# A change to a kernel

A Trainium2 kernel in raw Bass. Each change is traced through the code before it is run; then its result is given, and at the end why.

## The inputs

From the reference program:

~~~python
kernel_name = 'mk_vit_tower_d1_tok_img768_r4_afa6cb'
~~~

The reference program's inputs, by name, type and shape:

~~~text
x: float32 [8, 3, 128, 128]
L0_tok_ln_gamma: float32 [3840]
L0_tok_ln_beta: float32 [3840]
L0_tok_w: float32 [3840, 192]
L0_tok_b: float32 [192]
L0_attn_qkv_w: float32 [576, 192]
L0_attn_qkv_b: float32 [576]
L0_attn_out_w: float32 [192, 192]
L0_attn_out_b: float32 [192]
L0_ffn_router_w: float32 [8, 192]
L0_ffn_w1: float32 [8, 192, 768]
L0_ffn_b1: float32 [8, 768]
L0_ffn_w2: float32 [8, 768, 192]
L0_ffn_b2: float32 [8, 192]
~~~

## The kernel

This version passes the check below. Parts that the changes do not touch are left out, as marked.

~~~python
from contextlib import ExitStack
import concourse.bass as bass
from concourse import mybir
F32 = mybir.dt.float32
F32R = mybir.dt.float32r
U32 = mybir.dt.uint32
ALU = mybir.AluOpType
ACT = mybir.ActivationFunctionType
AX_X = mybir.AxisListType.X
P = 128
PATCH = 16
LN_EPS = 1e-5
HEADS = 12
STRIDE = 8
NEG = -1e30
def vit_tower(nc, x, tok_gamma, tok_beta, tok_w, tok_b, qkv_w, qkv_b, out_w, out_b,
              router_w, w1, b1, w2, b2, out):
    B, C, IMG, _ = x.shape
    D = tok_w.shape[1]
    E, _, F = w1.shape
    GRID = IMG // PATCH
    S = GRID * GRID
    T = B * S
    TT = T // P
    HD = D // HEADS
    NK = S // STRIDE
    SHIFTS = 5
    FEAT = SHIFTS * C * PATCH * PATCH
    QR = PATCH // 2
    REM = D - P
    FC = F // P
    SPAN = 3 * D + D + E
    OUT0, ROUT0 = 3 * D, 4 * D
    WROWS = 96
    HALO = 112
    NX = 8
# ... lines 37 to 40 left out
    with ExitStack() as ctx:
        def sb(name, shape, dt=F32):
            return ctx.enter_context(nc.sbuf_tensor(name, shape, dt))
        def sem(name):
            return ctx.enter_context(nc.semaphore(name))
        ps = ctx.enter_context(nc.psum_tensor("ps", [P, 8, 512], F32))
# ... lines 47 to 50 left out
        ident = band[:, BAND0:BAND0 + P]
        ones_f = sb("ones_f", [P, P])
# ... lines 53 to 66 left out
        img = early[:, 0:C * QR * IMG].rearrange("p (c q w) -> p c q w", c=C, q=QR)
        halo_g = early[:, C * QR * IMG:].rearrange("p (k w r) -> p k w r", k=2, w=GRID)
        gb_nat = sb("gb_nat", [P, 2, 3, SHIFTS * C])
        gb = sb("gb", [P, 2, SHIFTS, 3 * C])
        gb_halo = sb("gb_halo", [P, 2, 2])
        shifted = sb("shifted", [P, SHIFTS * 2 * C * D])
        wsh = shifted[:, :].rearrange("p (s h n) -> p s h n", s=SHIFTS, h=2)
        merge = sb("merge", [P, (2 * C + 4) * D])
        w_sum = merge[:, 0:2 * C * D].rearrange("p (h c n) -> p h c n", h=2, c=C)
        w_halo = merge[:, 2 * C * D:(2 * C + 2) * D].rearrange("p (k n) -> p k n", k=2)
        wm_halo = merge[:, (2 * C + 2) * D:].rearrange("p (k n) -> p k n", k=2)
        big_r = sb("big_r", [P, 2 * NX * T], F32R)
        xh = big_r[:, 0:NX * T].rearrange("p (k t) -> p k t", k=NX)
        xl = big_r[:, NX * T:].rearrange("p (k t) -> p k t", k=NX)
        sq = sb("sq", [P, 3, 2, T])
# ... lines 82 to 85 left out
        wsplit = [sb(f"wsplit{i}", [P, 3 * F + FC * 2 * D], F32R) for i in range(2)]
# ... lines 87 to 92 left out
        bias_row = sb("bias_row", [P, D])
        tokb_row = sb("tokb_row", [P, D])
        qkvb_row = sb("qkvb_row", [P, 3 * D])
        outb_row = sb("outb_row", [P, D])
        st4 = sb("st4", [P, 6, TT])
        h_raw = sb("h", [P, TT * D])
        h = h_raw[:, :].rearrange("p (t d) -> p t d", t=TT)
# ... lines 100 to 105 stand in the diff
        wat = sb("wat", [P, 3, SPAN], F32R)
        b1raw = sb("b1raw", [E * FC, P])
        b1t = sb("b1t", [P, E * FC])
        b2sb = sb("b2sb", [E, D])
# ... lines 110 to 115 left out
        n1 = n2 = norm[:, :].rearrange("p (t n) -> p t n", t=TT)
        tiles = [a.rearrange("p (w q x) -> p w q x", w=GRID, q=QR)
# ... lines 118 to 120 left out
        kv = shifted[:, 0:TT * 4 * D].rearrange("p (t s n) -> p t s n", t=TT, s=2)
        vbd = shifted[:, TT * 4 * D:TT * 4 * D + B * D].rearrange("p (b n) -> p b n", b=B)
        qtok = shifted[:, TT * 4 * D + B * D:TT * 4 * D + B * D + TT * D].rearrange("p (t n) -> p t n", t=TT)
        G, TG = 2, 2 * P
# ... lines 125 to 127 left out
        part_sum = [a.rearrange("p (r t n) -> p r t n", r=2, t=2) for a in (halo[:, 4 * D:8 * D], raw[:, 8 * D:12 * D])]
# ... lines 129 to 133 left out
        NS = NK + 2
        sc = sb("sc", [P, TT, NS, HEADS])
        pr = sb("pr", [P, TT, NS, HEADS])
# ... lines 137 to 158 left out
        d_img, d_gb, d_halo_w = sem("d_img"), sem("d_gb"), sem("d_halo_w")
        d_wsh = [[sem(f"d_wsh{half}_{s}") for s in range(SHIFTS)] for half in range(2)]
        d_bqk, c_edge, c_pick, s_wdup = sem("d_bqk"), sem("c_edge"), sem("c_pick"), sem("s_wdup")
        d_rows, d_small = sem("d_rows"), sem("d_small")
        d_stage = [sem("d_stage0"), sem("d_stage1")]
        d_out = sem("d_out")
        c_halo0, c_gath0, c_pool, c_band, c_shiftm, c_ones, c_mask = (
            sem(n) for n in ("c_halo0", "c_gath0", "c_pool", "c_band", "c_shiftm", "c_ones", "c_mask"))
        s_gbps, s_gb, s_m, s_gather = sem("s_gbps"), sem("s_gb"), sem("s_m"), sem("s_gather")
        s_xt, s_xhi, s_xlo, s_xsq, s_sqsum = (sem(n) for n in ("s_xt", "s_xhi", "s_xlo", "s_xsq", "s_sqsum"))
        s_ht, s_hcopy, s_hedge, s_hhi, s_hlo, s_hsq = (
            sem(n) for n in ("s_ht", "s_hcopy", "s_hedge", "s_hhi", "s_hlo", "s_hsq"))
        s_merge, s_whi, s_wlo = sem("s_merge"), sem("s_whi"), sem("s_wlo")
        s_watps, s_wathi, s_watlo = sem("s_watps"), sem("s_wathi"), sem("s_watlo")
        s_beta, s_emb, s_sumsq = sem("s_beta"), sem("s_emb"), sem("s_sumsq")
# ... lines 174 to 180 stand in the diff
        s_tok, s_kvsb = sem("s_tok"), sem("s_kvsb")
        s_kb, s_prod, s_near, s_sps, s_sc, s_mx, s_sub, s_exp = (
            sem(n) for n in ("s_kb", "s_prod", "s_near", "s_sps", "s_sc", "s_mx", "s_sub", "s_exp"))
        s_rden, s_ptps, s_pt, s_pv, s_pvn, s_o = (
            sem(n) for n in ("s_rden", "s_ptps", "s_pt", "s_pv", "s_pvn", "s_o"))
        s_ao = sem("s_ao")
        s_at, s_ahi, s_alo, s_op, s_h2 = (sem(n) for n in ("s_at", "s_ahi", "s_alo", "s_op", "s_h2"))
        s_n2t, s_n2hi, s_n2lo = sem("s_n2t"), sem("s_n2hi"), sem("s_n2lo")
        s_rt, s_gmax, s_gsub, s_gexp, s_gtop, s_gidx, s_goh, s_gden, s_gate = (
            sem(n) for n in ("s_rt", "s_gmax", "s_gsub", "s_gexp", "s_gtop", "s_gidx", "s_goh", "s_gden", "s_gate"))
        s_gtps, s_gt, s_b2, s_acc0 = sem("s_gtps"), sem("s_gt"), sem("s_b2"), sem("s_acc0")
        s_mm1, s_gelu, s_ghi, s_glo, s_mm2 = (sem(n) for n in ("s_mm1", "s_gelu", "s_ghi", "s_glo", "s_mm2"))
        s_w1hi, s_w2hi, s_w1lo, s_w2lo = (sem(n) for n in ("s_w1hi", "s_w2hi", "s_w1lo", "s_w2lo"))
        s_acc = sem("s_acc")
        s_rl, s_rlsb = sem("s_rl"), sem("s_rlsb")
# ... lines 196 to 207 stand in the diff
        PTB, PVB, ATB, OB, N2B = (6, 2), (0, 1), (3, 4), (5, 6), (0, 1)
        LAG = 3
        HPB = [0, 1, 2, 3]
        GTB = HPB[(2 * FC - LAG - 1) % 4]
        AB = [4, 5, 6, 7]
        WGROUPS = [(0, 0, 4, 0), (1, 0, 4, 0), (0, 4, 4, 384), (1, 4, 4, 384)]
        XGROUPS = 2 * C
        def gather_halo(eng, k):
            px = img.rearrange("p c q (w x) -> p w c q x", x=PATCH)
            g = nc.vector
            q_edge = QR - 1 if k == 0 else 0
            g.tensor_copy(halo_g[:, k, 1:GRID, 0:3 * QR].rearrange("p w (c q) -> p w c q", c=C),
                          px[:, 0:GRID - 1, :, :, PATCH - 1]).then_inc(s_gather, 1)
            g.tensor_copy(halo_g[:, k, 0:GRID - 1, 3 * QR:6 * QR].rearrange("p w (c q) -> p w c q", c=C),
                          px[:, 1:GRID, :, :, 0]).then_inc(s_gather, 1)
            g.tensor_copy(halo_g[:, k, :, 64:HALO].rearrange("p w (c x) -> p w c x", c=C),
# ... lines 224 to 230 stand in the diff
            nc.gpsimd.tensor_tensor(ws[:, W1L:W1L + F], st[:, 0:F], ws[:, W1H:W1H + F].bitcast(F32),
                                    ALU.subtract).then_inc(s_w1m, 1)
            pool.wait_ge(s_w1m, e + 1)
            pool.wait_ge(s_w1hi, e * 2 + 2)
            nc.gpsimd.tensor_tensor(ws[REM:P, W1R:W1R + F], st[REM:P, F:2 * F],
                                    ws[REM:P, W1R:W1R + F].bitcast(F32), ALU.subtract).then_inc(s_w1lo, 1)
            pool.wait_ge(s_w1lo, e + 1)
            pool.wait_ge(s_w2hi, e * 2 + 2)
            w2v = ws[:, W2S:].rearrange("p (c n) -> p c n", c=FC)
            nc.gpsimd.tensor_tensor(w2v[:, :, 0:D], st[:, 2 * F:].rearrange("p (c n) -> p c n", c=FC),
                                    w2v[:, :, D:].bitcast(F32), ALU.subtract).then_inc(s_w2lo, 1)
        def copy(o, a):
            return nc.scalar.activation(o, a, ACT.Copy)
        def split_high(slot, part):
            st, ws = staged[slot], wsplit[slot]
            if part < 2:
                to = (W1H, W1R)[part]
                copy(ws[:, to:to + F], st[:, part * F:(part + 1) * F]).then_inc(s_w1hi, 1)
            else:
                c = slice((part - 2) * FC // 2, (part - 1) * FC // 2)
                copy(ws[:, W2S:].rearrange("p (c n) -> p c n", c=FC)[:, c, D:],
                     st[:, 2 * F:].rearrange("p (c n) -> p c n", c=FC)[:, c]).then_inc(s_w2hi, 1)
# ... lines 253 to 266 left out
        SMALL_DMAS, BQK_DMAS = 4, 5
        def triple(dst, x_of, w_of, x_stationary):
            order = ((0, 0), (0, 1), (1, 0), (2, 2), (3, 2)) if x_stationary else \
                ((0, 0), (1, 0), (0, 1), (2, 2), (3, 2))
            for n, (a, b) in enumerate(order):
                lhs, rhs = (x_of(a), w_of(b)) if x_stationary else (w_of(b), x_of(a))
                mm = nc.tensor.matmul(dst, lhs, rhs, start=(n == 0), stop=(n == 4))
# ... lines 274 to 284 left out
        STAGE_DMAS = 4
        @block.sync
        def _(sp):
# ... lines 288 to 293 left out
            for half in range(2):
                for s in range(SHIFTS):
                    lo = half * P + OFF[s]
                    first, last = max(0, lo), min(2 * P, lo + P)
# ... lines 298 to 324 left out
        def _(pool):
# ... lines 326 to 377 left out
            then(nc.gpsimd.tensor_tensor(tri_p[:], tri[:],
                                         group8[:, :].unsqueeze(1).broadcast_to([P, NK, 8]), ALU.mult))
# ... lines 380 to 386 left out
            for c in range(1, C):
                pool.wait_ge(s_xsq, 2 * c + 2)
                for half in range(2):
                    if c > 1:
                        pool.wait_ge(s_sqsum, 2 * (c - 2) + half + 1)
                    nc.gpsimd.tensor_tensor(sq[:, 0, half], sq[:, 0, half], sq[:, c, half],
                                            ALU.add).then_inc(s_sqsum, 1)
# ... lines 394 to 399 stand in the diff
                                        neg_half[:, 0:2], ALU.pow).then_inc(s_rs, 1)
            pool.wait_ge(c_ones, 4)
            for g in range(G):
                ts = slice(2 * g, 2 * g + 2)
                pool.wait_ge(s_stat, g + 1)
                nc.gpsimd.tensor_tensor(st4[:, 5, ts], st4[:, 4, ts], neg_half[:, ts], ALU.pow).then_inc(s_pow, 1)
                if g == 0:
                    rstd(0, 0)
            rstd(0, 1)
            pool.wait_ge(d_rows, 16 * 3)
            for t in range(TT):
                pool.wait_ge(s_kvsb, 3 * t + 3)
# ... lines 412 to 422 stand in the diff
            with pool.Fori(1, E // 2) as i:
                for slot in range(2):
                    split_low(pool, i * 2 + slot, slot)
        @block.scalar
        def _(act):
            gv = tok_gamma.rearrange("(h p k) -> p h k", h=2, k=SHIFTS * C)
            bv = tok_beta.rearrange("(h p k) -> p h k", h=2, k=SHIFTS * C)
            act.dma_start(gb_nat[:, :, 0, :], gv).then_inc(d_gb, 16)
            act.dma_start(gb_nat[:, :, 1, :], bv).then_inc(d_gb, 16)
            act.wait_ge(d_img, 16 * B)
            retile(copy, 1)
            for g in range(XGROUPS):
# ... lines 435 to 441 stand in the diff
                        dst = sq[:, c]
                    dst = dst.rearrange("p k (r w) -> p k r w", w=GRID)[:, :, :, 4 * wh:4 * wh + 4]
                    nc.scalar.activation(dst, src, ACT.Copy if out_t is xh else ACT.Square).then_inc(s_done, 1)
            for k in range(2):
                for wh in range(2):
                    act.wait_ge(s_ht, 2 * k + wh + 1)
                    src = ps[:, HB[2 * k + wh], :].rearrange("p (w b y h) -> p h b y w", w=4, b=B, h=2)
                    dst = x_halo[:, k].rearrange("p (b y w) -> p b y w", b=B, y=GRID)[:, :, :, 4 * wh:4 * wh + 4]
                    copy(dst[0:64], src[0:64, k]).then_inc(s_hcopy, 1)
                    to, of = ((1, 0), (0, 1))[k]
                    rows = GRID - 1
                    copy(dst[64:HALO, :, to:to + rows], src[64:HALO, 1 - k, :, of:of + rows]).then_inc(s_hcopy, 1)
            act.wait_ge(s_hcopy, 8)
# ... lines 455 to 479 stand in the diff
                     ps[:, banks[g], :].rearrange("p (k t) -> p k t", k=2)).then_inc(done, 1)
            def transposed_q(g):
                cols = slice(g * TG, (g + 1) * TG)
                act.wait_ge(s_qt, g + 1)
                nc.scalar.activation(qt[:, 0, cols], ps[:, QB, 0:TG], ACT.Identity, bias=bqk[:, 0:1]).then_inc(s_qtsb, 1)
                nc.scalar.activation(qt[0:REM, 1, cols], ps[0:REM, QB, TG:2 * TG], ACT.Identity,
                                     bias=bqk[0:REM, 1:2]).then_inc(s_qtsb, 1)
            def token_major(t):
                b0 = 3 * (t % 2)
                act.wait_ge(s_tok, t + 1)
                copy(kv[:, t, 0], ps[:, b0, 0:2 * D]).then_inc(s_kvsb, 1)
                copy(kv[:, t, 1], ps[:, b0 + 1, 0:2 * D]).then_inc(s_kvsb, 1)
                copy(qtok[:, t], ps[:, b0 + 2, 0:D]).then_inc(s_kvsb, 1)
# ... lines 493 to 508 left out
            nc.scalar.activation(kts[0:REM, 1], ps[0:REM, KB, S:2 * S], ACT.Identity,
                                 bias=bqk[0:REM, 3:4]).then_inc(s_ktsb, 1)
# ... lines 511 to 525 left out
            def pair(i, last):
                for j in range(2 * FC):
                    k, f, slot = i * (2 * FC) + j, j % FC, j // FC
                    act.wait_ge(s_mm1, k + 1)
                    nc.scalar.activation(gf[:, j % NG], ps[:, HPB[j % 4], :], ACT.Gelu,
                                         bias=b1t[:, bass.ds(k, 1)]).then_inc(s_gelu, 1)
# ... lines 532 to 543 left out
        def _(pe):
# ... lines 545 to 550 left out
            dst = ps[:, 0, 0:2 * (SHIFTS - 1) * 9].rearrange("p (h s k) -> p s h k", h=2, s=SHIFTS - 1)
            for s, m in enumerate((from_right[:], from_left[:])):
                nc.tensor.matmul(dst[:, s].rearrange("p h (k c) -> p h k c", c=C), m,
                                 gb_nat[:, :, :, (s + 1) * C:(s + 2) * C], start=True, stop=True)
            for s, half, mats in ((2, 0, ((1, PATCH - P), (0, PATCH))), (2, 1, ((1, PATCH),)),
                                  (3, 0, ((0, -PATCH),)), (3, 1, ((0, P - PATCH), (1, -PATCH)))):
                for n, (of, by) in enumerate(mats):
# ... lines 558 to 566 stand in the diff
                                             tiles[c][:, wx].rearrange("p q x -> p (q x)"), ident)
                mm.then_inc(s_xt, 1)
            pe.wait_ge(c_pick, 4)
            dst = ps[0:HALO, 0, GBH0:GBH0 + 4]
            for c in range(C):
                left = PICK0 - QR * c
                right = left - C * QR
                nc.tensor.matmul(dst, pick_left[:, left:left + HALO], gb_nat[:, :, 0:2, C + c],
                                 start=(c == 0), stop=False)
                nc.tensor.matmul(dst, pick_right[:, right:right + HALO], gb_nat[:, :, 0:2, 2 * C + c],
                                 start=False, stop=False)
            for c in range(C):
                above = BAND0 - 64 - PATCH * c
                nc.tensor.matmul(dst[:, 0:2], band[0:PATCH, above:above + HALO], gb_nat[0:PATCH, 0, 0:2, 3 * C + c],
                                 start=False, stop=False)
            for c in range(C):
                below = PICK0 - 64 - PATCH * c
                mm = nc.tensor.matmul(dst[:, 2:4], pick_last[:, below:below + HALO], gb_nat[:, 1, 0:2, 4 * C + c],
                                      start=False, stop=(c == C - 1))
            mm.then_inc(s_gbps, 1)
            pe.wait_ge(s_gather, 2 * GATHERS)
            for n in range(4):
                k, wh = n // 2, n % 2
                pe.wait_ge(s_xsq, n + 1)
                pe.wait_ge(s_xlo, n + 1)
# ... lines 592 to 605 stand in the diff
                tok = slice(t * P, (t + 1) * P)
                nc.tensor.matmul(ps[:, EMB0 + t, 0:LMH], xh[rows(ch), ch, tok], wlmh[rows(ch), ch, :],
                                 start=(ch == 0), stop=False)
                return nc.tensor.matmul(ps[:, EMB0 + t, D:LMH], xl[rows(ch), ch, tok], wlmh[rows(ch), ch, D:],
                                        start=False, stop=(ch == NX - 1))
            def weight_sums(ch):
# ... lines 612 to 618 stand in the diff
            pe.wait_ge(s_m, 4)
            pe.wait_ge(s_wlo, 1)
            for ch in range(C):
# ... lines 622 to 633 stand in the diff
                for n in range(3):
                    lhs = sq[:, 0, n, tok] if n < 2 else sq_halo[0:HALO, 0, tok]
                    rhs = mcol[:, n, :] if n < 2 else ones_f[0:HALO, 0:2]
# ... lines 637 to 655 stand in the diff
            for ch in range(C, NX):
                mm = weight_sums(ch)
            mm.then_inc(s_emb, 1)
            for g in range(G):
                for t in (2 * g, 2 * g + 1):
# ... lines 661 to 666 stand in the diff
                    pe.wait_ge(ready, count(t))
                    for r in range(2):
                        mm = nc.tensor.transpose(ps[:, banks[g], r * TG + n * P:r * TG + (n + 1) * P],
                                                 src[:, t, r * P:(r + 1) * P], ident)
                mm.then_inc(done, 1)
            pe.wait_ge(s_watlo, 4)
            pe.wait_ge(s_wathi, 5)
            def nx(cols):
                return lambda a: nt[:, a, cols]
            def wx_(cols):
                return lambda b: wat[:, b, cols]
            def transposed_q(g):
                cols = slice(NT0 + g * TG, NT0 + (g + 1) * TG)
                triple(ps[:, QB, 0:TG], nx(cols), wx_(slice(0, P)), False)
                triple(ps[:, QB, TG:2 * TG], nx(cols), wx_(slice(P, 2 * P)), False).then_inc(s_qt, 1)
            def token_major(t):
# ... lines 683 to 686 left out
                before = slice(NT0 + t * P - 1, NT0 + (t + 1) * P - 1)
# ... lines 688 to 711 left out
            for b in range(B):
                tok = slice(b * S, (b + 1) * S)
                rows = slice(b % 2 * S, (b % 2 + 1) * S)
# ... lines 715 to 717 left out
                mm = nc.tensor.matmul(ps[rows, SB, c0 + 64:c0 + 96], qt[0:REM, 1, tok],
# ... lines 719 to 721 left out
            for n in range(TT):
# ... lines 723 to 725 left out
                for b in (2 * n, 2 * n + 1):
                    mm = nc.tensor.matmul(ps[0:WROWS, VB[n], (b % 2) * D:(b % 2 + 1) * D],
# ... lines 728 to 730 left out
            for g in range(G):
                pe.wait_ge(s_exp, g + 1)
                for n in range(2):
                    mm = nc.tensor.transpose(ps[0:WROWS, PTB[g], n * P:(n + 1) * P],
# ... lines 735 to 743 left out
            for g in range(G):
# ... lines 745 to 747 left out
                for n in range(2):
                    tok = slice((2 * g + n) * P, (2 * g + n + 1) * P)
                    mm = triple(ps[:, OB[g], n * D:(n + 1) * D], lambda a: aot[:, a, tok],
# ... lines 751 to 782 left out
            for t in range(TT):
                mm = nc.tensor.transpose(ps[:, 7, t * E:(t + 1) * E], lgt[:, t * P:(t + 1) * P], ident[0:E, 0:E])
# ... lines 785 to 791 left out
            def steps(i, last):
                for j in range(2 * FC):
# ... lines 794 to 801 left out
                    if last and j == 2 * FC - LAG - 1:
                        pe.wait_ge(s_gate, 1)
                        for t in range(TT):
                            mm = nc.tensor.transpose(ps[0:E, HPB[j % 4], t * P:(t + 1) * P], gates[:, t], ident)
                        mm.then_inc(s_gtps, 1)
                    if last and j == 2 * FC - LAG:
# ... lines 808 to 812 left out
        @block.vector
        def _(dve):
            def tt(o, a, b, op):
                return nc.vector.tensor_tensor(o, a, b, op)
# ... lines 817 to 822 stand in the diff
            nc.vector.tensor_copy(gb[:, :, 0].rearrange("p h (k c) -> p h k c", c=C),
                                  gb_nat[:, :, :, 0:C]).then_inc(s_gb, 1)
            dve.wait_ge(s_gb, 2)
            nc.vector.tensor_reduce(mcol[:], gb[:, :, :, 6:8].rearrange("p h s k -> p h k s"), AX_X,
                                    ALU.add).then_inc(s_m, 1)
            dve.wait_ge(s_m, 1)
            nc.vector.tensor_copy(wlmh[:, 0:2 * C, D:D + 2].rearrange("p (h c) k -> p h c k", h=2),
                                  mcol[:, :, :].unsqueeze(2).broadcast_to([P, 2, C, 2])).then_inc(s_m, 1)
            dve.wait_ge(c_ones, 4)
# ... lines 832 to 841 stand in the diff
            nc.vector.memset(halo_rows[:, 0, :, 0], 0.0).then_inc(s_hedge, 1)
            nc.vector.memset(halo_rows[:, 1, :, GRID - 1], 0.0).then_inc(s_hedge, 1)
# ... lines 844 to 855 stand in the diff
                                  ps[0:HALO, 0, GBH0:GBH0 + 4]).then_inc(s_gb, 1)
            for half in range(2):
                for s in range(SHIFTS):
                    dve.wait_ge(d_wsh[half][s], 16)
                    for c in range(C):
                        src = wsh[:, s, half, c * D:(c + 1) * D]
                        dst = w_sum[:, half, c]
                        gam = gb[:, half, s, c:c + 1]
                        if s == 0:
                            ins = nc.vector.tensor_scalar(dst, src, gam, None, ALU.mult)
                        else:
                            dve.wait_ge(s_merge, half * C * SHIFTS + (s - 1) * C + c + 1)
                            ins = nc.vector.scalar_tensor_tensor(out=dst, in0=src, scalar=gam, in1=dst,
                                                                 op0=ALU.mult, op1=ALU.add)
                        ins.then_inc(s_merge, 1)
                if half == 1:
# ... lines 872 to 877 left out
                tt(wlmh[:, ch, 0:D], w_sum[:, half], wlmh[:, ch, HIGH0:].bitcast(F32),
                   ALU.subtract).then_inc(s_wlo, 1)
                if half == 0:
                    dve.wait_ge(s_hhi, 1)
                    tt(xl[0:HALO, 2 * C:NX], x_halo[0:HALO], xh[0:HALO, 2 * C:NX].bitcast(F32),
                       ALU.subtract).then_inc(s_hlo, 1)
            dve.wait_ge(s_whi, 3)
            ch = slice(2 * C, NX)
            tt(wlmh[0:HALO, ch, 0:D], wm_halo[0:HALO], wlmh[0:HALO, ch, HIGH0:].bitcast(F32),
               ALU.subtract).then_inc(s_wlo, 1)
            n_chain = [0]
            def link(ins):
                n_chain[0] += 1
                ins.then_inc(s_dve, 1)
                dve.wait_ge(s_dve, n_chain[0])
# ... lines 893 to 912 stand in the diff
                link(nc.vector.tensor_scalar(st4[:, 0, ts].unsqueeze(2), ps[:, EMB0 + 2 * g:EMB0 + 2 * g + 2, D:D + 1],
                                             -1.0 / FEAT, None, ALU.mult))
# ... lines 915 to 931 stand in the diff
            def statistics(which, g, src, ready, count):
                for t in (2 * g, 2 * g + 1):
                    dve.wait_ge(ready, count(t))
                    nc.vector.bn_stats(bn[:, which, t], src[:, t]).then_inc(s_bn, 1)
# ... lines 936 to 939 left out
                nc.vector.tensor_scalar(ve[:, which, 2 * g:2 * g + 2].unsqueeze(2), mv[:, which, 2 * g:2 * g + 2, 1:2],
                                        LN_EPS, None, ALU.add).then_inc(s_ve, 1)
            def normalised(which, g, src, dst):
                dve.wait_ge(s_rs, which * G + g + 1)
                for t in (2 * g, 2 * g + 1):
                    for o, a, n in ((0, 0, D), (D, P, REM)):
                        nc.vector.tensor_scalar(dst[:, t, o:o + n], src[:, t, a:a + n], mv[:, which, t, 0:1],
                                                rs[:, which, t:t + 1], ALU.subtract, ALU.mult).then_inc(s_n, 1)
            def low_parts(g, hi_ready, banks, dst, done):
                dve.wait_ge(hi_ready, g + 1)
                cols = slice(g * TG, (g + 1) * TG)
# ... lines 951 to 961 stand in the diff
            low_parts(1, s_nhi, NTB, nt[:, :, NT0:], s_nlo)
            def near_scores(t):
                dve.wait_ge(s_kvsb, 3 * t + 3)
                tt(qb[:, t], qtok[:, t], qkvb_row[:, 0:D], ALU.add).then_inc(s_qb, 1)
# ... lines 966 to 968 left out
                tt(prod[:, r], kb[:, t], qb[:, t].unsqueeze(1).broadcast_to([P, 2, D]),
                   ALU.mult).then_inc(s_prod, 1)
                dve.wait_ge(s_prod, t + 1)
                nc.vector.tensor_reduce(sc[:, t, NK:],
                                        prod[:, r].rearrange("p s (g d) -> p s g d", d=HD), AX_X,
                                        ALU.add).then_inc(s_near, 1)
# ... lines 975 to 987 left out
            def scores(g):
                ts = slice(2 * g, 2 * g + 2)
# ... lines 990 to 992 left out
                tt(sc[:, ts, 0:NK], ps[:, SB, g * 2 * HEADS * NK:(g + 1) * 2 * HEADS * NK]
                   .rearrange("p (t g j) -> p t j g", t=2, j=NK), m4[:, :, 0:NK], ALU.add).then_inc(s_sc, 1)
                tt(sc[:, ts, NK:], sc[:, ts, NK:], m4[:, :, NK:], ALU.add).then_inc(s_sc, 1)
                dve.wait_ge(s_sc, 2 * g + 2)
                nc.vector.tensor_reduce(mx[:, ts], sc[:, ts].rearrange("p t s g -> p t g s"), AX_X,
                                        ALU.max).then_inc(s_mx, 1)
                dve.wait_ge(s_mx, g + 1)
                tt(sc[:, ts], sc[:, ts], mx[:, ts].unsqueeze(2).broadcast_to([P, 2, NS, HEADS]),
                   ALU.subtract).then_inc(s_sub, 1)
            def near_values(g):
                ts = slice(2 * g, 2 * g + 2)
                acc_g = part_sum[g]
# ... lines 1005 to 1024 stand in the diff
                dve.wait_ge(s_rden, g + 1)
                link(tt(acc_g[:, 0].rearrange("p t (g d) -> p t g d", d=HD),
                        acc_g[:, 1].rearrange("p t (g d) -> p t g d", d=HD),
                        rden[:, ts].unsqueeze(3).broadcast_to([P, 2, HEADS, HD]), ALU.mult))
                bias_v = qkvb_row[:, 2 * D:].unsqueeze(1).broadcast_to([P, 2, D])
                tt(ao[:, ts, 0:D], acc_g[:, 0], bias_v, ALU.add)
                tt(ao[:, ts, D:], acc_g[:, 0, :, P:D], bias_v[:, :, P:D], ALU.add).then_inc(s_ao, 1)
            near_scores(0)
            key_blocks()
            near_scores(1)
            scores(0)
            v_blocks(0)
            near_scores(2)
# ... lines 1038 to 1046 stand in the diff
            outputs(1)
            def residual(g):
                dve.wait_ge(s_hb, 1)
                dve.wait_ge(s_op, g + 1)
                ts = slice(2 * g, 2 * g + 2)
                tt(h2[:, ts], hb[:, ts], ps[:, OB[g], 0:2 * D].rearrange("p (t n) -> p t n", t=2),
                   ALU.add).then_inc(s_h2, 1)
# ... lines 1054 to 1056 left out
            normalised(1, 0, h2, n2)
            residual(1)
            low_parts(0, s_n2hi, N2B, n2t, s_n2lo)
            normalised(1, 1, h2, n2)
# ... lines 1061 to 1139 left out
~~~

## The check

Each version is built for the chip and then run in the instruction-level simulator with its race detector on. The run must end, and the outputs must be finite and agree with the reference within bounds. A version can fail by a data race, a semaphore race, a deadlock, NaN or inf, wrong values, a read of memory that it has not written, or a refusal by the build. The simulator fills memory that was never written with NaN and refuses most reads of bytes that still belong to an earlier tile.

## Change 1, to the kernel above

~~~diff
--- before.py
+++ after.py
@@ -100,6 +100,7 @@
         PICK0, PICKW = HALO - QR, 2 * HALO - QR
         pick_left, pick_right, pick_last = (h_raw[:, n * PICKW:(n + 1) * PICKW] for n in range(3))
         t_a = sb("t_a", [P, TT, D])
+        w_beta = t_a[:, 0:C]
         raw = sb("raw", [P, 9 * 2 * P])
         wraw = raw[0:WROWS, :].rearrange("p (n d) -> p n d", n=9)
         hb = raw[:, 0:TT * D].rearrange("p (t d) -> p t d", t=TT)
@@ -174,7 +175,8 @@
         s_stat, s_pow, s_u, s_urow = sem("s_stat"), sem("s_pow"), sem("s_u"), sem("s_urow")
         s_t1, s_t2, s_h = sem("s_t1"), sem("s_t2"), sem("s_h")
         s_bn, s_mv, s_ve, s_rs, s_n = (sem(n) for n in ("s_bn", "s_mv", "s_ve", "s_rs", "s_n"))
-        s_hb, s_tile, s_vs, s_vssb = sem("s_hb"), sem("s_tile"), sem("s_vs"), sem("s_vssb")
+        s_hb, s_vssb = sem("s_hb"), sem("s_vssb")
+        s_tile = [sem(f"s_tile{c}") for c in range(C)]
         s_nt, s_nhi, s_nlo = sem("s_nt"), sem("s_nhi"), sem("s_nlo")
         s_qt, s_qtsb, s_kbd = sem("s_qt"), sem("s_qtsb"), sem("s_kbd")
         s_vps, s_vbd = sem("s_vps"), sem("s_vbd")
@@ -196,12 +198,15 @@
         s_b2add = sem("s_b2add")
         s_kst, s_ktsb, s_den, s_nv = sem("s_kst"), sem("s_ktsb"), sem("s_den"), sem("s_nv")
         s_qb = sem("s_qb")
+        s_wbeta = sem("s_wbeta")
+        s_nvp = sem("s_nvp")
         s_evl, s_w1m, s_dve = sem("s_evl"), sem("s_w1m"), sem("s_dve")
         block = ctx.enter_context(nc.Block())
         XB = [1, 2, 3, 4, 5, 6]
         HB = [1, 2, 3, 4]
         WB = [5, 6, 5, 6]
         EMB0, SQB, UB, BETAB = 1, 7, 0, 7
+        BETA0 = 300
         SQ0 = 256
         GBH0 = 96
         NTB, QB, KB, VB, SB = (5, 6), 7, 6, (6, 0, 1, 2), 7
@@ -224,7 +229,12 @@
                           px[:, :, :, q_edge, :]).then_inc(s_gather, 1)
         GATHERS = 3
         def retile(copy_op, c):
-            copy_op(tiles[c], img[:, c].rearrange("p q (w x) -> p w q x", x=PATCH)).then_inc(s_tile, 1)
+            copy_op(tiles[c], img[:, c].rearrange("p q (w x) -> p w q x", x=PATCH)).then_inc(s_tile[c], 1)
+        def by_near_p(engine, g, s):
+            ts = slice(2 * g, 2 * g + 2)
+            return engine.tensor_tensor(part_sum[g][:, s].rearrange("p t (g d) -> p t g d", d=HD),
+                                        kv[:, ts, s, D:].rearrange("p t (g d) -> p t g d", d=HD),
+                                        pr[:, ts, NK + s].unsqueeze(3).broadcast_to([P, 2, HEADS, HD]), ALU.mult)
         def split_low(pool, e, slot):
             st, ws = staged[slot], wsplit[slot]
             pool.wait_ge(s_w1hi, e * 2 + 1)
@@ -394,6 +404,7 @@
             pool.wait_ge(s_hsq, 1)
             nc.gpsimd.tensor_tensor(sq_halo[0:HALO, 0], sq_halo[0:HALO, 0], sq_halo[0:HALO, 1],
                                     ALU.add).then_inc(s_sqsum, 1)
+            split_low(pool, 0, 0)
             def rstd(which, g):
                 pool.wait_ge(s_ve, which * G + g + 1)
                 nc.gpsimd.tensor_tensor(rs[:, which, 2 * g:2 * g + 2], ve[:, which, 2 * g:2 * g + 2],
@@ -412,11 +423,15 @@
                 nc.gpsimd.tensor_tensor(kb[:, t], kv[:, t, :, 0:D],
                                         qkvb_row[:, D:2 * D].unsqueeze(1).broadcast_to([P, 2, D]),
                                         ALU.add).then_inc(s_kb, 1)
+                if t == TT - 1:
+                    pool.wait_ge(s_exp, 1)
+                    by_near_p(nc.gpsimd, 0, 1).then_inc(s_nvp, 1)
             pool.wait_ge(s_h, TT)
             pool.wait_ge(s_watps, 4)
             nc.gpsimd.tensor_tensor(hb[:], h[:], outb_row[:, :].unsqueeze(1).broadcast_to([P, TT, D]),
                                     ALU.add).then_inc(s_hb, 1)
-            split_low(pool, 0, 0)
+            pool.wait_ge(s_exp, 2)
+            by_near_p(nc.gpsimd, 1, 1).then_inc(s_nvp, 1)
             rstd(1, 0)
             rstd(1, 1)
             split_low(pool, 1, 1)
@@ -435,7 +450,7 @@
                 c, wh = g // 2, g % 2
                 act.wait_ge(s_xt, g + 1)
                 src = ps[:, XB[g], :].rearrange("p (w r k) -> p k r w", w=4, k=2)
-                for out_t, s_done in ((xh, s_xhi), (sq, s_xsq)):
+                for out_t, s_done in ((xh, s_xhi), (sq, s_xsq))[c == C - 1:]:
                     if out_t is xh:
                         dst = xh[:, c:2 * C:C, :]
                     else:
@@ -455,25 +470,27 @@
             act.wait_ge(s_hedge, 2)
             copy(xh[0:HALO, 2 * C:NX], x_halo[0:HALO]).then_inc(s_hhi, 1)
             nc.scalar.activation(sq_halo[0:HALO], x_halo[0:HALO], ACT.Square).then_inc(s_hsq, 1)
+            act.wait_ge(d_small, 16 * SMALL_DMAS)
+            copy(wraw[:, 0:8, D:], wraw[:, 0:8, P:D]).then_inc(s_wdup, 1)
+            copy(wraw[0:E, 8, D:], wraw[0:E, 8, P:D]).then_inc(s_wdup, 1)
             for half in range(2):
                 act.wait_ge(s_merge, C * SHIFTS * (half + 1))
                 copy(wlmh[:, half * C:half * C + C, HIGH0:], w_sum[:, half]).then_inc(s_whi, 1)
             act.wait_ge(s_merge, 2 * C * SHIFTS + 2)
             copy(wlmh[0:HALO, 2 * C:NX, HIGH0:], wm_halo[0:HALO]).then_inc(s_whi, 1)
-            act.wait_ge(d_small, 16 * SMALL_DMAS)
-            copy(wraw[:, 0:8, D:], wraw[:, 0:8, P:D]).then_inc(s_wdup, 1)
-            copy(wraw[0:E, 8, D:], wraw[0:E, 8, P:D]).then_inc(s_wdup, 1)
             for n, (rem, _, _, col) in enumerate(WGROUPS):
                 act.wait_ge(s_watps, n + 1)
                 width = 384 if col == 0 else SPAN - 384
                 copy(wat[:, 2 if rem else 0, col:col + width], ps[:, WB[n], 0:width]).then_inc(s_wathi, 1)
-                if n == 3:
-                    copy(b1t[:], ps[:, WB[n], 400:400 + E * FC]).then_inc(s_wathi, 1)
+                if n == 1:
+                    act.wait_ge(d_stage[0], 16 * STAGE_DMAS)
+                    split_high(0, 0)
+                    split_high(0, 1)
+            copy(b1t[:], ps[:, WB[3], 400:400 + E * FC]).then_inc(s_wathi, 1)
+            split_high(0, 2)
+            split_high(0, 3)
             act.wait_ge(s_emb, 1)
             copy(u_part[:], ps[:, UB, 0:D]).then_inc(s_u, 1)
-            act.wait_ge(d_stage[0], 16 * STAGE_DMAS)
-            for part in range(4):
-                split_high(0, part)
             def high_parts(g, ps_ready, banks, dst, done):
                 act.wait_ge(ps_ready, g + 1)
                 copy(dst[:, 0:4:2, g * TG:(g + 1) * TG],
@@ -558,9 +575,9 @@
                     mm = nc.tensor.matmul(dst[:, s, half], shift(by), gb_nat[:, of, :, (s + 1) * C:(s + 2) * C],
                                           start=(n == 0), stop=(n == len(mats) - 1))
             mm.then_inc(s_gbps, 1)
-            pe.wait_ge(s_tile, C)
             for g in range(XGROUPS):
                 c, wh = g // 2, g % 2
+                pe.wait_ge(s_tile[c], 1)
                 for w in range(4):
                     wx = 4 * wh + w
                     mm = nc.tensor.transpose(ps[:, XB[g], w * P:(w + 1) * P],
@@ -592,14 +609,6 @@
                 for w in range(4):
                     mm = nc.tensor.transpose(ps[0:HALO, HB[n], w * P:(w + 1) * P], halo_g[:, k, 4 * wh + w, :], ident)
                 mm.then_inc(s_ht, 1)
-            def beta_times(half):
-                for s in range(SHIFTS):
-                    pe.wait_ge(d_wsh[half][s], 16)
-                    for c in range(C):
-                        nc.tensor.matmul(ps[:, BETAB, 0:D],
-                                         gb[:, half, s, C + c:C + c + 1].broadcast_to([P, P]),
-                                         wsh[:, s, half, c * D:(c + 1) * D],
-                                         start=(half + s + c == 0), stop=False)
             def rows(ch):
                 return slice(0, P if ch < 2 * C else HALO)
             def embed(ch, t):
@@ -612,7 +621,11 @@
                 return nc.tensor.matmul(ps[:, UB, 0:LMH], ones_r[rows(ch), :], wlmh[rows(ch), ch, :],
                                         start=(ch == 0), stop=(ch == NX - 1))
             pe.wait_ge(s_gb, 3)
-            beta_times(0)
+            for s in range(SHIFTS):
+                pe.wait_ge(d_wsh[0][s], 16)
+                for c in range(C - 1):
+                    nc.tensor.matmul(ps[:, BETAB, 0:D], gb[:, 0, s, C + c:C + c + 1].broadcast_to([P, P]),
+                                     wsh[:, s, 0, c * D:(c + 1) * D], start=(s + c == 0), stop=False)
             pe.wait_ge(s_hcopy, 8)
             pe.wait_ge(s_xlo, XGROUPS)
             pe.wait_ge(s_xhi, XGROUPS)
@@ -622,12 +635,26 @@
                 weight_sums(ch)
                 for t in range(TT):
                     embed(ch, t)
-            beta_times(1)
             pe.wait_ge(d_halo_w, 16 * HALO_W_DMAS)
             for k in range(2):
-                mm = nc.tensor.matmul(ps[:, BETAB, 0:D], gb_halo[0:HALO, k, 1:2].broadcast_to([HALO, P]),
-                                      w_halo[0:HALO, k], start=False, stop=(k == 1))
-            mm.then_inc(s_beta, 1)
+                nc.tensor.matmul(ps[:, BETAB, 0:D], gb_halo[0:HALO, k, 1:2].broadcast_to([HALO, P]),
+                                 w_halo[0:HALO, k], start=False, stop=(k == 1))
+            def small_transposes(groups):
+                for n in groups:
+                    rem, r0, nr, _ = WGROUPS[n]
+                    if n >= 2:
+                        pe.wait_ge(s_watlo, n - 1)
+                    for r in range(nr):
+                        mm = nc.tensor.transpose(ps[:, WB[n], r * WROWS:(r + 1) * WROWS],
+                                                 wraw[:, r0 + r, rem * P:(rem + 1) * P], ident[0:WROWS, 0:WROWS])
+                    if r0:
+                        mm = nc.tensor.transpose(ps[:, WB[n], 384:384 + E], wraw[0:E, 8, rem * P:(rem + 1) * P],
+                                                 ident[0:E, 0:E])
+                    if n == 3:
+                        mm = nc.tensor.transpose(ps[:, WB[n], 400:400 + E * FC], b1raw[:], ident[0:E * FC, 0:E * FC])
+                    mm.then_inc(s_watps, 1)
+            pe.wait_ge(s_wdup, 2)
+            small_transposes((0, 1))
             pe.wait_ge(s_sqsum, 5)
             for t in range(TT):
                 tok = slice(t * P, (t + 1) * P)
@@ -637,19 +664,7 @@
                     mm = nc.tensor.matmul(ps[:, SQB, SQ0 + 2 * t:SQ0 + 2 * t + 2], lhs, rhs,
                                           start=(n == 0), stop=(n == 2))
             mm.then_inc(s_sumsq, 1)
-            pe.wait_ge(s_wdup, 2)
-            for n, (rem, r0, nr, _) in enumerate(WGROUPS):
-                if n >= 2:
-                    pe.wait_ge(s_watlo, n - 1)
-                for r in range(nr):
-                    mm = nc.tensor.transpose(ps[:, WB[n], r * WROWS:(r + 1) * WROWS],
-                                             wraw[:, r0 + r, rem * P:(rem + 1) * P], ident[0:WROWS, 0:WROWS])
-                if r0:
-                    mm = nc.tensor.transpose(ps[:, WB[n], 384:384 + E], wraw[0:E, 8, rem * P:(rem + 1) * P],
-                                             ident[0:E, 0:E])
-                if n == 3:
-                    mm = nc.tensor.transpose(ps[:, WB[n], 400:400 + E * FC], b1raw[:], ident[0:E * FC, 0:E * FC])
-                mm.then_inc(s_watps, 1)
+            small_transposes((2, 3))
             pe.wait_ge(s_wlo, 3)
             pe.wait_ge(s_hhi, 1)
             pe.wait_ge(s_hlo, 1)
@@ -661,6 +676,12 @@
                     for ch in range(C, NX):
                         mm = embed(ch, t)
                 mm.then_inc(s_emb, 1)
+                if g == 0:
+                    pe.wait_ge(s_wbeta, 4 * SHIFTS)
+                    for c in range(C):
+                        mm = nc.tensor.matmul(ps[:, BETAB, BETA0:BETA0 + D], ones_f[:], w_beta[:, c],
+                                              start=(c == 0), stop=(c == C - 1))
+                    mm.then_inc(s_beta, 1)
             def transposes(g, src, ready, count, banks, done):
                 for n in range(2):
                     t = 2 * g + n
@@ -817,6 +838,9 @@
             for edge in (wsh[0:32, 2, 0], wsh[0:32, 4, 0], wsh[96:P, 1, 1], wsh[96:P, 3, 1]):
                 nc.vector.memset(edge, 0.0).then_inc(c_edge, 1)
             nc.vector.memset(w_halo[:], 0.0).then_inc(c_halo0, 1)
+            dve.wait_ge(d_img, 16 * B)
+            retile(nc.vector.tensor_copy, 0)
+            retile(nc.vector.tensor_copy, 2)
             dve.wait_ge(s_gbps, 1)
             nc.vector.tensor_copy(gb[:, :, 1:], ps[:, 0, 0:2 * (SHIFTS - 1) * 9]
                                   .rearrange("p (h s k) -> p h s k", h=2, s=SHIFTS - 1)).then_inc(s_gb, 1)
@@ -832,10 +856,7 @@
             nc.vector.tensor_copy(wlmh[0:HALO, 2 * C:NX, D:D + 2],
                                   ones_f[0:HALO, 0:4].rearrange("p (k n) -> p k n", k=2)).then_inc(s_m, 1)
             nc.vector.tensor_copy(ones_r[:], ones_f[:]).then_inc(s_m, 1)
-            dve.wait_ge(d_img, 16 * B)
             dve.wait_ge(c_gath0, 1)
-            retile(nc.vector.tensor_copy, 0)
-            retile(nc.vector.tensor_copy, 2)
             gather_halo(dve, 0)
             gather_halo(dve, 1)
             halo_rows = x_halo[64:HALO].rearrange("p k (b y w) -> p k b y w", b=B, y=GRID)
@@ -844,12 +865,14 @@
             for g in range(XGROUPS):
                 c, wh = g // 2, g % 2
                 dve.wait_ge(s_xt, g + 1)
-                dve.wait_ge(s_xhi, g + 1)
-                dve.wait_ge(s_xsq, g + 1)
                 src = ps[:, XB[g], :].rearrange("p (w r k) -> p k r w", w=4, k=2)
                 def part(tensor):
                     return tensor[:, c:2 * C:C, :].rearrange("p k (r w) -> p k r w", w=GRID)[
                         :, :, :, 4 * wh:4 * wh + 4]
+                if c == C - 1:
+                    nc.vector.tensor_copy(part(xh), src).then_inc(s_xhi, 1)
+                dve.wait_ge(s_xhi, g + 1)
+                dve.wait_ge(s_xsq, g + 1)
                 tt(part(xl), src, part(xh).bitcast(F32), ALU.subtract).then_inc(s_xlo, 1)
             dve.wait_ge(s_gbps, 2)
             nc.vector.tensor_copy(gb_halo[0:HALO].rearrange("p k g -> p (k g)"),
@@ -893,20 +916,42 @@
             dve.wait_ge(c_mask, E)
             link(nc.vector.tensor_reduce(mask[:, 0:NK], tri_p[:], AX_X, ALU.add))
             link(nc.vector.tensor_reduce(mask[:, NK:], near[:], AX_X, ALU.min))
-            for n, (rem, _, _, col) in enumerate(WGROUPS):
-                width = 384 if col == 0 else SPAN - 384
-                dve.wait_ge(s_wathi, n + 1 + (n == 3))
-                rows = slice(REM, P) if rem else slice(0, P)
-                tt(wat[rows, 2 if rem else 1, col:col + width], ps[rows, WB[n], 0:width],
-                   wat[rows, 2 if rem else 0, col:col + width].bitcast(F32), ALU.subtract).then_inc(s_watlo, 1)
-            dve.wait_ge(s_beta, 1)
+            def small_low_parts(groups):
+                for n in groups:
+                    rem, _, _, col = WGROUPS[n]
+                    width = 384 if col == 0 else SPAN - 384
+                    dve.wait_ge(s_wathi, n + 1 + (n == 3))
+                    rows = slice(REM, P) if rem else slice(0, P)
+                    tt(wat[rows, 2 if rem else 1, col:col + width], ps[rows, WB[n], 0:width],
+                       wat[rows, 2 if rem else 0, col:col + width].bitcast(F32), ALU.subtract).then_inc(s_watlo, 1)
+            def beta_rows(s, count):
+                last = C - 1
+                for half, c, before in ((1, last, 2), (1, 0, 4), (0, last, 2), (1, 1, 4)):
+                    src, bet = wsh[:, s, half, c * D:(c + 1) * D], gb[:, half, s, C + c:C + c + 1]
+                    if s == 0 and half == 1:
+                        ins = nc.vector.tensor_scalar(w_beta[:, c], src, bet, None, ALU.mult)
+                    else:
+                        dve.wait_ge(s_wbeta, count + 1 - before)
+                        ins = nc.vector.scalar_tensor_tensor(out=w_beta[:, c], in0=src, scalar=bet, in1=w_beta[:, c],
+                                                             op0=ALU.mult, op1=ALU.add)
+                    ins.then_inc(s_wbeta, 1)
+                    count += 1
+            small_low_parts((0, 1))
+            beta_rows(0, 0)
+            beta_rows(1, 4)
+            small_low_parts((2, 3))
+            for s in range(2, SHIFTS):
+                beta_rows(s, 4 * s)
             dve.wait_ge(s_sumsq, 1)
-            dve.wait_ge(d_rows, 16 * 3)
-            tt(bias_row[:], ps[:, BETAB, 0:D], tokb_row[:], ALU.add).then_inc(s_urow, 1)
             link(nc.vector.tensor_scalar(st4[:, 1], ps[:, SQB, SQ0:SQ0 + 2 * TT:2], 1.0 / FEAT, None, ALU.mult))
             dve.wait_ge(s_emb, 1)
             dve.wait_ge(s_u, 1)
             tt(u_sum[:], ps[:, UB, HIGH0:LMH], u_part[:], ALU.add).then_inc(s_urow, 1)
+            def bias():
+                dve.wait_ge(s_beta, 1)
+                dve.wait_ge(d_rows, 16 * 3)
+                link(tt(bias_row[:], ps[:, BETAB, 0:D], tokb_row[:], ALU.add))
+                tt(bias_row[:], ps[:, BETAB, BETA0:BETA0 + D], bias_row[:], ALU.add).then_inc(s_urow, 1)
             def patch_statistics(g):
                 ts = slice(2 * g, 2 * g + 2)
                 dve.wait_ge(s_emb, g + 2)
@@ -915,17 +960,17 @@
                 link(tt(st4[:, 2, ts], st4[:, 0, ts], st4[:, 0, ts], ALU.mult))
                 link(tt(st4[:, 3, ts], st4[:, 1, ts], st4[:, 2, ts], ALU.subtract))
                 nc.vector.tensor_scalar(st4[:, 4, ts], st4[:, 3, ts], LN_EPS, None, ALU.add).then_inc(s_stat, 1)
-            def embedding(g):
-                tiles_g = (2 * g, 2 * g + 1)
-                for t in tiles_g:
+            def less_mean(g):
+                for t in (2 * g, 2 * g + 1):
                     nc.vector.scalar_tensor_tensor(out=t_a[:, t], in0=u_sum[:], scalar=st4[:, 0, t:t + 1],
                                                    in1=ps[:, EMB0 + t, HIGH0:LMH], op0=ALU.mult,
                                                    op1=ALU.add).then_inc(s_t1, 1)
-                for t in tiles_g:
+                for t in (2 * g, 2 * g + 1):
                     dve.wait_ge(s_t1, t + 1)
                     tt(t_a[:, t], t_a[:, t], ps[:, EMB0 + t, 0:D], ALU.add).then_inc(s_t2, 1)
+            def embedding(g):
                 dve.wait_ge(s_pow, g + 1)
-                for t in tiles_g:
+                for t in (2 * g, 2 * g + 1):
                     dve.wait_ge(s_t2, t + 1)
                     nc.vector.scalar_tensor_tensor(out=h[:, t], in0=t_a[:, t], scalar=st4[:, 5, t:t + 1],
                                                    in1=bias_row[:], op0=ALU.mult, op1=ALU.add).then_inc(s_h, 1)
@@ -951,11 +996,16 @@
                 tt(dst[:, 1:4:2, cols], ps[:, banks[g], :].rearrange("p (k t) -> p k t", k=2),
                    dst[:, 0:4:2, cols].bitcast(F32), ALU.subtract).then_inc(done, 1)
             patch_statistics(0)
+            dve.wait_ge(s_beta, 1)
+            less_mean(0)
+            bias()
+            dve.wait_ge(s_urow, 2)
             embedding(0)
             statistics(0, 0, h, s_h, lambda t: t + 1)
             patch_statistics(1)
+            less_mean(1)
+            normalised(0, 0, h, n1)
             embedding(1)
-            normalised(0, 0, h, n1)
             statistics(0, 1, h, s_h, lambda t: t + 1)
             low_parts(0, s_nhi, NTB, nt[:, :, NT0:], s_nlo)
             normalised(0, 1, h, n1)
@@ -1005,20 +1055,17 @@
                 dve.wait_ge(s_exp, g + 1)
                 nc.vector.tensor_reduce(den[:, ts], pr[:, ts].rearrange("p t s g -> p t g s"), AX_X,
                                         ALU.add).then_inc(s_den, 1)
-                for s in range(2):
-                    nc.vector.tensor_tensor(acc_g[:, s].rearrange("p t (g d) -> p t g d", d=HD),
-                                            kv[:, ts, s, D:].rearrange("p t (g d) -> p t g d", d=HD),
-                                            pr[:, ts, NK + s].unsqueeze(3).broadcast_to([P, 2, HEADS, HD]),
-                                            ALU.mult).then_inc(s_nv, 1)
+                by_near_p(nc.vector, g, 0).then_inc(s_nv, 1)
                 dve.wait_ge(s_den, g + 1)
                 nc.vector.reciprocal(rden[:, ts], den[:, ts]).then_inc(s_rden, 1)
-                dve.wait_ge(s_nv, 3 * g + 2)
+                dve.wait_ge(s_nv, 2 * g + 1)
+                dve.wait_ge(s_nvp, g + 1)
                 tt(acc_g[:, 0], acc_g[:, 0], acc_g[:, 1], ALU.add).then_inc(s_nv, 1)
             def outputs(g):
                 ts = slice(2 * g, 2 * g + 2)
                 acc_g = part_sum[g]
                 dve.wait_ge(s_pv, g + 1)
-                dve.wait_ge(s_nv, 3 * g + 3)
+                dve.wait_ge(s_nv, 2 * g + 2)
                 tt(acc_g[:, 1], acc_g[:, 0], ps[:, PVB[g], 0:2 * D].rearrange("p (t n) -> p t n", t=2),
                    ALU.add).then_inc(s_pvn, 1)
                 dve.wait_ge(s_pvn, g + 1)
@@ -1038,9 +1085,9 @@
             v_blocks(1)
             v_blocks(2)
             v_blocks(3)
-            near_values(0)
             near_scores(3)
             scores(1)
+            near_values(0)
             outputs(0)
             near_values(1)
             low_parts(0, s_ahi, ATB, aot, s_alo)
~~~

### Trace

1. Hunks in order.
- `w_beta = t_a[:, 0:C]` aliases t_a slots 0 to 2.
- `s_tile` becomes a list of three. `s_vs` and `s_tile` leave the old line. `s_wbeta`, `s_nvp` and `BETA0 = 300` are new.
- `retile` increments `s_tile[c]`. `by_near_p` takes an engine.
- Pool: `split_low(pool, 0, 0)` moves ahead of rstd. Pool takes the s=1 near-value products, increments `s_nvp`, and waits for s_exp 1 and 2.
- ACT: the xh copy for c == 2 is dropped. The wraw copies move ahead of the whi copies. split_high(0, …) moves between the wathi copies.
- PE: per-tile waits. Beta on PE keeps half 0, c 0 and 1, plus halo. Small transposes are split (0,1)/(2,3) around sumsq. A ones_f × w_beta matmul goes to bank 7, columns 300:492.
- DVE: retiles 0 and 2 move before the gb copy. DVE makes xh for c == 2. beta_rows is added. The bias takes two adds. less_mean is split off. near_values(0) moves after scores(1), and the s_nv counts change.

2. beta_rows coverage. The old sum has half 0 and half 1, c 0 to 2. PE now does half 0, c 0 and 1. DVE does (1,2), (1,0), (0,2), (1,1), so all six are present for each s. Counts at s=0: (1,2) gives 1, (1,0) gives 2, (0,2) waits 2+1-2 = 1 and gives 3, (1,1) gives 4. At s=1: (1,2) waits 3, the previous writer of c=2. (1,0) waits 2, (0,2) waits 5, (1,1) waits 4. At s=4, (1,1) has count 19 and waits 16, its writer at s=3. The end value is 20 = 4 * SHIFTS, which PE waits for.

3. Does the w_beta alias get overwritten early? less_mean(0) writes t_a 0 and 1 after `dve.wait_ge(s_beta, 1)`, incremented by the last PE reader. less_mean(1) writes slots 2 and 3 later on the same queue. The columns fit: 300 + 192 = 492, within 512. The operands are F32 on both sides.

4. Is bank 7 shared safely? PE closes the beta/halo group, then writes sumsq at 256:264. Neither group is open when the third one starts with `start=(c == 0)`, so no sum is lost. Reads need another look. DVE issues beta_rows through s=4, whose last instruction makes s_wbeta 20, and only then `dve.wait_ge(s_sumsq, 1)` and `link(... ps[:, SQB, SQ0:...] ...)`, a read of bank 7. PE after the g == 0 embeds waits only `pe.wait_ge(s_wbeta, 4 * SHIFTS)` and writes bank 7. Once the twentieth row is done, PE may write while DVE reads the statistic. Nothing DVE increments after that read reaches PE before this matmul. The columns are disjoint, but the Trainium skill's PSUM page says two engines on one bank and quadrant collide whatever the columns. This is an unordered pair.

5. The c == 2 x path. For g=4, both ACT and DVE wait `s_xt >= 5`. ACT then runs Square on `ps[:, XB[4], :]`, bank 5. DVE runs `nc.vector.tensor_copy(part(xh), src)` on bank 5 at once, and its `dve.wait_ge(s_xsq, g + 1)` now follows the copy. For g=5 the same happens in bank 6. For g=0 to 3 DVE still waits for both ACT reads first. The old s_xsq wait protects no bytes that `tt(part(xl), ...)` needs, so its work is to keep two readers off one bank. The same PSUM page includes read against read. This is a second unordered pair. The s_xhi increments are in order, since DVE waited for 4 at g=3 before adding 5.

6. The moved retiles. Previously PE's `pe.wait_ge(s_tile, C)` followed DVE retiles that stood after the gb copy from bank 0. Now they precede `dve.wait_ge(s_gbps, 1)`. PE after s_gbps 1 needs s_tile[0..2] and `c_pick` 4, then writes `dst = ps[0:HALO, 0, GBH0:GBH0 + 4]` in bank 0. DVE may still be in `tensor_copy(gb[:, :, 1:], ps[:, 0, 0:72])`. The removed position was the only printed order between them. The c_pick writers are left out. Six transposition groups lie between, so real overlap is less likely here, but no printed semaphore orders the pair.

7. Bias. `link(tt(bias_row, BETAB 0:D, tokb_row))`, then an in-place add at BETA0, each reading one PSUM input. s_urow reaches 1 at u_sum and 2 at bias, and DVE waits 2 before embedding(0). less_mean(0) reads u_sum with several linked instructions between, as long as patch_statistics(0) runs first, which it does.

8. Banks 5 and 6 for the small transposes. PE waits s_xlo 6 earlier, and each xlo comes after xhi and xsq, so groups (0,1) are safe. Groups (2,3) wait s_watlo 1 and 2. b1t makes s_wathi 5, and DVE's n == 3 waits 5. That wait too keeps readers of one bank apart.

9. Deadlock. Pool gives s_sqsum 5 before split_low. split_low needs ACT's split_high, parts 2 and 3 behind s_watps 4, which needs PE past s_sqsum 5 and DVE's small_low_parts(0,1). Those need s_wathi 2, issued before the d_stage wait. No cycle is printed. What the stage DMAs wait for is left out.

10. Near values. kb for t=3 is issued before Pool waits s_exp 1. scores(1) needs near_scores(3), hence s_kb 4, already given. s_nv: g=0 gives 1, sum gives 2; g=1 gives 3, then 4. The waits 2g+1 and 2g+2 match. `s_nvp` precedes the sum. part_sum[1][:, 1] is raw columns 10D:12D, and wraw's readers are done by s_watps 4. The operands are in SBUF, legal for Pool. The aliases of `halo` are left out.

11. The arithmetic, counts and cycle checks hold. Three pairs on one bank are no longer ordered: ACT Square with the DVE copy in banks 5 and 6, PE GBH0 with the DVE gb copy in bank 0, and PE w_beta with the DVE statistic read in bank 7. The bank 5/6 pair starts from the same semaphore and is nearly certain to overlap. The write/read pairs are possible by schedule and are what an order-based detector would name. The forecast is a PSUM bank conflict. The doubt is whether the detector works by bank or by bytes, since the bytes are disjoint or only read.

Verdict before the run: it fails with a data race (chance of passing: 36 in 100).

### Result

The version failed with a data race.

~~~text
PsumBankConflict: PSUM bank conflict (core 0): PE WRITE(ps) and the earlier DVE READ(ps) both use PSUM bank 0, partitions 0-31, and nothing orders them: the earlier instruction is DVE instruction #8 and engine PE is only synchronized with DVE instructions through #7.
Prior Instruction I-1570 : DVE TensorCopy wait:S[s_gbps]>=1 out=[dt.float32@gb_set+9:[[90, 128], [45, 2], [1, 36]]] in=[dt.float32@ps_set:[[4096, 128], [1, 72]]]  update:S[s_gb]++1
Current Instruction I-720 :  PE Matmult wait:S[c_pick]>=4 out=[dt.float32@ps_set+96:[[4096, 112], [1, 4]]] in=[dt.float32@gb_nat_set+3:[[90, 128], [45, 2], [15, 2]], dt.float32@h_set+104:[[768, 128], [1, 112]]] start_tensor_calc=True stop_tensor_calc=False tile_size=(128, 128) tile_position=(0, 0) 
~~~

## Trying a fix

Step 6 found this fault: DVE instruction #8 is the `gb[:, :, 1:]` read of bank 0, while PE, synchronized through #7, writes `GBH0`. PE needs `s_gb` 1 there. Steps 4 and 5 show the same slip; the statistic read and the `s_xsq` wait must move earlier.

~~~diff
--- before.py
+++ after.py
@@ -585,4 +585,5 @@
                 mm.then_inc(s_xt, 1)
             pe.wait_ge(c_pick, 4)
+            pe.wait_ge(s_gb, 1)
             dst = ps[0:HALO, 0, GBH0:GBH0 + 4]
             for c in range(C):
@@ -870,8 +871,8 @@
                     return tensor[:, c:2 * C:C, :].rearrange("p k (r w) -> p k r w", w=GRID)[
                         :, :, :, 4 * wh:4 * wh + 4]
+                dve.wait_ge(s_xsq, g + 1)
                 if c == C - 1:
                     nc.vector.tensor_copy(part(xh), src).then_inc(s_xhi, 1)
                 dve.wait_ge(s_xhi, g + 1)
-                dve.wait_ge(s_xsq, g + 1)
                 tt(part(xl), src, part(xh).bitcast(F32), ALU.subtract).then_inc(s_xlo, 1)
             dve.wait_ge(s_gbps, 2)
@@ -941,8 +942,8 @@
             beta_rows(1, 4)
             small_low_parts((2, 3))
+            dve.wait_ge(s_sumsq, 1)
+            link(nc.vector.tensor_scalar(st4[:, 1], ps[:, SQB, SQ0:SQ0 + 2 * TT:2], 1.0 / FEAT, None, ALU.mult))
             for s in range(2, SHIFTS):
                 beta_rows(s, 4 * s)
-            dve.wait_ge(s_sumsq, 1)
-            link(nc.vector.tensor_scalar(st4[:, 1], ps[:, SQB, SQ0:SQ0 + 2 * TT:2], 1.0 / FEAT, None, ALU.mult))
             dve.wait_ge(s_emb, 1)
             dve.wait_ge(s_u, 1)
~~~

The first `s_gb` increment belongs to the bank 0 copy, so PE's write follows it. `s_wbeta` 20 now follows the linked statistic read, and Square ends before the DVE copy starts. No count changes. Each new wait has its producer earlier: `s_gbps` 1, `s_sumsq` before the transposes of groups 2 and 3, `s_xt` for Square. The remaining risk is a hidden fault, likely in the unprinted `halo` aliases that Pool's earlier near-value product writes. Chance of passing: 77 in 100.

The patched version passed the check.

The run confirms that `pe.wait_ge(s_gb, 1)` cures the reported fault; the patched version was not run on a chip. No hunk was run alone, and neither of the other two touches the bank 0 pair, so the run does not show that they are needed. By the rule below their two pairs need an order as well. The `s_xsq` wait gives up the overlap of Square with the DVE copy for `c == 2`. Linking the statistic before `beta_rows(2, 8)` holds the later rows until it completes; a PE wait before the `w_beta` matmul could order that pair instead.

## Why change 1 failed

The rule is that accesses by two different engines among TensorE, ScalarE and VectorE to one bank in a common 32-partition quadrant need an order, even at disjoint columns and even when both are reads. Here they are a TensorE write and a VectorE read. It stands in the Trainium skill's PSUM page. Before the change the read stood ahead of both DVE retiles, and `pe.wait_ge(s_tile, C)` covered it. The skill says an overlap on a chip raises PSUM_COLLISION and can give wrong read data; whether these two would overlap is unclear.

The trace in hindsight. The forecast of a PSUM bank conflict was right, and step 6 decided it. One detail of step 1 is false and has no bearing on the fault: only parts 0 and 1 of `split_high(0, …)` move between the wathi copies, while parts 2 and 3 follow the last of them, the `b1t` copy. The result settles step 11's doubt for a PE write against a DVE read: it counts by bank. It does not settle read against read. Step 5's ACT and DVE pair and step 4's bank 7 pair were mended in the same patch and were never run alone, so "nearly certain to overlap" stays untested. The patched version passed with the left-out `c_pick` writers, stage DMA waits and `halo` aliases as they were, so none of them hid a fault that this check finds.

To carry over. When instructions that increment a semaphore move earlier on their engine, list every PSUM access they now precede, and check whether another engine's wait on them was the only thing ordering its use of the same bank and quadrant, even at other columns.
